# A change to a kernel

A Trainium2 kernel in raw Bass. Each change is traced through the code before it is run; then its result is given, and at the end why.

## The inputs

From the reference program:

~~~python
kernel_name = 'mk_rec_standalone_d1_rec_r8_21c91a'
~~~

The reference program's inputs, by name, type and shape:

~~~text
r_dense: float32 [512, 13]
r_sparse_idx: int32 [512, 26]
L0_rec_emb_tables: float32 [26, 12500, 64]
L0_rec_dw1: float32 [13, 64]
L0_rec_db1: float32 [64]
L0_rec_dw2: float32 [64, 64]
L0_rec_db2: float32 [64]
L0_rec_ow1: float32 [2079, 512]
L0_rec_ob1: float32 [512]
L0_rec_ow2: float32 [512, 256]
L0_rec_ob2: float32 [256]
L0_rec_ow3: float32 [256, 128]
L0_rec_ob3: float32 [128]
L0_rec_ow4: float32 [128, 1]
L0_rec_ob4: float32 [1]
~~~

## The kernel

This version passes the check below.

~~~python
from contextlib import ExitStack
import concourse.bass as bass
from concourse import mybir
B = 512
NF = 26
V = 12500
D = 64
ND = 13
NE = NF + 1
H1, H2, H3 = 512, 256, 128
P = 128
TILES = B // P
FIELD_CHUNKS = NF // 2
QUAD = 32
SLOTS = 7
QUAD_SLOTS = [6, 6, 7, 7]
PLACES = 4 * SLOTS
DENSE_PLACE = SLOTS - 1
IDLE_PLACE = 2 * SLOTS - 1
SPARSE_PLACES = [SLOTS * q + s for q in range(4) for s in range(QUAD_SLOTS[q])]
ONES_ROW = PLACES
CHUNKS = FIELD_CHUNKS + SLOTS
W_GROUP = 2
W_GROUPS = CHUNKS // W_GROUP
EVEN = (FIELD_CHUNKS + 1) // 2
ODD = FIELD_CHUNKS // 2
BANK_FROM = [0, 72, P]
AHEAD = 5
LAYER2_AT = {9: (0, 1), 11: (2,)}
LAG = 2
FIRST, LAST = 0, TILES - 1
PAIR_STEPS = [(0,), (1, 2, 3), (4, 5, 6)]
PARTS = len(PAIR_STEPS)
Z1_STEPS = [(0, 1), (1, 2), (2, 4)]
STEPS = len(Z1_STEPS)
LAYER2_STEPS = [[(0, 0)], [(0, 1), (1, 0), (1, 1)], [(0, 2), (0, 3), (1, 2), (1, 3)]]
DENSE_X, DENSE_W1, DENSE_W2, DENSE_B1, DENSE_B2 = 0, B, B + D, B + 2 * D, B + 2 * D + 1
DENSE_COLS = B + 2 * D + 2
IDENT, OW2, OW3 = 0, P, P + 4 * H2
OW4 = OW3 + 2 * H3
OB2, OB3, OB4 = OW4 + 1, OW4 + 3, OW4 + 4
SMALL_COLS = OW4 + 5
F32 = mybir.dt.float32
I32 = mybir.dt.int32
ACT = mybir.ActivationFunctionType
ALU = mybir.AluOpType
def build(nc, idx, tables, dense_pack, small_pack, w1, out):
    with ExitStack() as ctx:
        def sb(name, shape, dt=F32):
            return ctx.enter_context(nc.sbuf_tensor(name, shape, dt))
        def ps(name, shape):
            return ctx.enter_context(nc.psum_tensor(name, shape, F32))
        def sem(name):
            return ctx.enter_context(nc.semaphore(name))
        idx_raw = sb("idx_raw", [P, TILES, NF], I32)
        idx_wrap = sb("idx_wrap", [P, TILES, NF], I32)
        idx_pos = sb("idx_pos", [P, TILES, NF], I32)
        table_base = sb("table_base", [P, TILES, NF], I32)
        rows = sb("rows", [P, TILES, NF], I32)
        gathered = sb("gathered", [P, NF, D])
        dense_sb = sb("dense_sb", [D, DENSE_COLS])
        small = sb("small", [P, SMALL_COLS])
        dense_h = sb("dense_h", [D, B])
        dense_emb = sb("dense_emb", [D, B])
        w = sb("w", [P, CHUNKS, H1])
        emb = sb("emb", [P, P, PLACES])
        pairs = sb("pairs", [P, SLOTS, P])
        z1 = sb("z1", [P, H1])
        z1t = sb("z1t", [P, H1 // P, P])
        z2t = sb("z2t", [P, H2 // P, P])
        z3t = sb("z3t", [P, P])
        y = sb("y", [1, B])
        ident = small[:, IDENT:IDENT + P]
        ow2 = small[:, OW2:OW2 + 4 * H2].rearrange("p (k n) -> p k n", k=4)
        ow3 = small[:, OW3:OW3 + 2 * H3].rearrange("p (k n) -> p k n", k=2)
        ow4 = small[:, OW4:OW4 + 1]
        turned = [ps(f"turned{i}", [P, 512]) for i in range(2)]
        acc = ps("acc", [P, H1])
        inter = [ps(f"inter{i}", [P, 512]) for i in range(2)]
        bank_a, bank_b, bank_c = (ps(f"bank_{x}", [P, 512]) for x in "abc")
        dense_mm1, dense_mm2 = bank_a[0:D, :], bank_b[0:D, :]
        z1_turned = [bank_a[:, 0:P], bank_b[:, 0:P], bank_c[:, 0:2 * P]]
        z2_ps = [bank_a[:, 0:P], bank_b[:, 0:P]]
        z3_ps = inter[0][:, 0:P]
        y_ps = inter[1][0:1, 0:P]
        idx_in = sem("idx_in")
        later_idx_in = sem("later_idx_in")
        base_made = sem("base_made")
        idx_step = sem("idx_step")
        rows_ready = sem("rows_ready")
        rows_done = sem("rows_done")
        dense_in = sem("dense_in")
        small_in = sem("small_in")
        w_in = [sem(f"w_in{i}") for i in range(W_GROUPS)]
        dense_mm = sem("dense_mm")
        dense_act = sem("dense_act")
        ones_set = sem("ones_set")
        chunk_in = [sem(f"chunk_in{c}") for c in range(FIELD_CHUNKS)]
        chunk_free = sem("chunk_free")
        even_kept = sem("even_kept")
        odd_kept = sem("odd_kept")
        pe_went_on = sem("pe_went_on")
        dense_placed = sem("dense_placed")
        inter_done = sem("inter_done")
        moved_act = sem("moved_act")
        moved_dve = sem("moved_dve")
        acc_done = sem("acc_done")
        z1_done = sem("z1_done")
        z1_turn = sem("z1_turn")
        z1t_done = sem("z1t_done")
        z2_mm = sem("z2_mm")
        z2_act = sem("z2_act")
        z2_dve = sem("z2_dve")
        z3_mm = sem("z3_mm")
        z3_act = sem("z3_act")
        y_mm = sem("y_mm")
        y_done = sem("y_done")
        y_out = sem("y_out")
        block = ctx.enter_context(nc.Block())
        def place(s):
            return SPARSE_PLACES[s]
        def move(copy, k, quads):
            b0, b1 = BANK_FROM[k:k + 2]
            for j in quads:
                for q in range(4):
                    top = QUAD_SLOTS[q]
                    src = inter[k][QUAD * j:QUAD * j + PLACES, 0:(b1 - b0) // 4 * PLACES] \
                        .rearrange("p (n g) -> p n g", g=PLACES)[:, :, SLOTS * q:SLOTS * q + top]
                    dst = pairs[QUAD * q:QUAD * q + PLACES, 0:top, b0:b1] \
                        .rearrange("p s (n j) -> p n s j", j=4)[:, :, :, j]
                    last = copy(dst, src)
            return last
        @block.sync
        def _(sp):
            sp.dma_start(idx_raw[:, 0:1, :], idx[:, 0:1, :]).then_inc(idx_in, 16)
            sp.dma_start(idx_raw[:, 1:TILES, :], idx[:, 1:TILES, :]).then_inc(later_idx_in, 16)
            for g in range(W_GROUPS):
                groups = slice(g * W_GROUP, (g + 1) * W_GROUP)
                sp.dma_start(w[:, groups, :], w1[:, groups, :]).then_inc(w_in[g], 16)
            sp.wait_ge(y_done, TILES)
            sp.dma_start(out, y[:]).then_inc(y_out, 16)
            sp.wait_ge(y_out, 16)
        @block.gpsimd
        def _(pool):
            nc.gpsimd.iota(table_base[:], pattern=[[0, TILES], [V, NF]], base=0,
                           channel_multiplier=0).then_inc(base_made, 1)
            for t in range(TILES):
                pool.wait_ge(rows_ready if t == 0 else rows_done, 1)
                if t:
                    pool.wait_ge(chunk_free, (t + 1) * FIELD_CHUNKS)
                    pool.wait_ge(inter_done, 2 * t)
                for s in range(NF):
                    pool.indirect_dma_start(
                        out=gathered[:, s, :], out_offset=None, in_=tables,
                        in_offset=bass.IndirectOffsetOnAxis(ap=rows[:, t, s:s + 1], axis=0),
                    ).then_inc(chunk_in[s // 2], 16)
        @block.tensor
        def _(pe):
            pe.sem_inc(chunk_free, FIELD_CHUNKS)
            pe.wait_ge(dense_in, 16)
            nc.tensor.matmul(dense_mm1, dense_sb[0:ND, DENSE_W1:DENSE_W1 + D],
                             dense_sb[0:ND, DENSE_X:DENSE_X + B], start=True, stop=True).then_inc(dense_mm, 1)
            pe.wait_ge(dense_act, 1)
            nc.tensor.matmul(dense_mm2, dense_sb[:, DENSE_W2:DENSE_W2 + D],
                             dense_h[:], start=True, stop=True).then_inc(dense_mm, 1)
            pe.wait_ge(small_in, 16)
            def kept(t, c, more):
                if c % 2 == 0:
                    pe.wait_ge(even_kept, t * EVEN + c // 2 + more)
                else:
                    pe.wait_ge(odd_kept, t * ODD + c // 2 + more)
            def turn(t, c, first=False):
                pe.wait_ge(chunk_in[c], t * 32 + 32)
                if c >= 2 or not first:
                    kept(t, c, 0)
                nc.tensor.transpose(turned[c % 2][:, 0:P], gathered[:, 2 * c:2 * c + 2, :]
                                    .rearrange("p f d -> p (f d)"), ident).then_inc(chunk_free, 1)
            def field_product(t, c, first=False):
                kept(t, c, 1)
                if first and c % W_GROUP == 0:
                    pe.wait_ge(w_in[c // W_GROUP], 16)
                nc.tensor.matmul(acc[:], emb[:, :, place(2 * c)], w[:, c, :], start=(c == 0), stop=False)
            def interactions(t):
                kept(t, FIELD_CHUNKS - 1, 1)
                kept(t, FIELD_CHUNKS - 2, 1)
                pe.wait_ge(dense_placed, t + 1)
                pe.sem_inc(pe_went_on, 1)
                for k in range(2):
                    for b in range(BANK_FROM[k], BANK_FROM[k + 1]):
                        j, n = b % 4, (b - BANK_FROM[k]) // 4
                        mm = nc.tensor.matmul(inter[k][QUAD * j:QUAD * j + PLACES, n * PLACES:(n + 1) * PLACES],
                                              emb[0:D, b, :], emb[0:D, b, :], start=True, stop=True)
                    mm.then_inc(inter_done, 1)
            def pair_product(t, part, first=False):
                if part == 0:
                    pe.wait_ge(moved_act, t * 2 + 2)
                    pe.wait_ge(moved_dve, t * 2 + 2)
                    if first:
                        for g in range((FIELD_CHUNKS + 1) // W_GROUP, W_GROUPS):
                            pe.wait_ge(w_in[g], 16)
                for slot in PAIR_STEPS[part]:
                    last = slot == SLOTS - 1
                    mm = nc.tensor.matmul(acc[:], pairs[:, slot, :], w[:, FIELD_CHUNKS + slot, :],
                                          start=False, stop=last)
                if last:
                    mm.then_inc(acc_done, 1)
            def z1_to_features(t):
                for step, (k0, k1) in enumerate(Z1_STEPS):
                    pe.wait_ge(z1_done, t * STEPS + step + 1)
                    for k in range(k0, k1):
                        mm = nc.tensor.transpose(z1_turned[step][:, (k - k0) * P:(k - k0 + 1) * P],
                                                 z1[:, k * P:(k + 1) * P], ident)
                    mm.then_inc(z1_turn, 1)
            def layer2(t, steps=range(STEPS)):
                for step in steps:
                    pe.wait_ge(z1t_done, t * STEPS + step + 1)
                    for m, k in LAYER2_STEPS[step]:
                        mm = nc.tensor.matmul(z2_ps[m], ow2[:, k, m * P:(m + 1) * P],
                                              z1t[:, k, :], start=(k == 0), stop=(k == H1 // P - 1))
                        if k == H1 // P - 1:
                            mm.then_inc(z2_mm, 1)
            def layer3(t):
                pe.wait_ge(z2_act, t + 1)
                nc.tensor.matmul(z3_ps, ow3[:, 0, :], z2t[:, 0, :], start=True, stop=False)
                pe.wait_ge(z2_dve, t + 1)
                nc.tensor.matmul(z3_ps, ow3[:, 1, :], z2t[:, 1, :], start=False, stop=True) \
                  .then_inc(z3_mm, 1)
            def layer4(t):
                pe.wait_ge(z3_act, t + 1)
                nc.tensor.matmul(y_ps, ow4, z3t[:], start=True, stop=True).then_inc(y_mm, 1)
            for c in range(AHEAD):
                turn(0, c, first=True)
            for c in range(AHEAD):
                field_product(0, c, first=True)
            def tile(t, first=False, last=False):
                for c in range(AHEAD, FIELD_CHUNKS):
                    turn(t, c)
                    if c - LAG >= AHEAD:
                        field_product(t, c - LAG, first)
                    if last and c in LAYER2_AT:
                        layer2(t - 1, LAYER2_AT[c])
                held = FIELD_CHUNKS - (2 if last else 1)
                for c in range(FIELD_CHUNKS - LAG, held):
                    field_product(t, c, first)
                interactions(t)
                for c in range(held, FIELD_CHUNKS):
                    field_product(t, c, first)
                if not first and not last:
                    layer2(t - 1)
                for part in range(PARTS):
                    if not last:
                        turn(t + 1, part)
                    pair_product(t, part, first)
                if not last:
                    turn(t + 1, PARTS)
                if not first:
                    layer3(t - 1)
                z1_to_features(t)
                if not last:
                    field_product(t + 1, 0)
                    for c in range(PARTS + 1, AHEAD):
                        turn(t + 1, c)
                    field_product(t + 1, 1)
                if not first:
                    layer4(t - 1)
                if not last:
                    for c in range(2, AHEAD):
                        field_product(t + 1, c)
            tile(FIRST, first=True)
            with pe.Fori(FIRST + 1, LAST) as t:
                tile(t)
            tile(LAST, last=True)
            layer2(LAST)
            layer3(LAST)
            layer4(LAST)
        @block.scalar
        def _(act):
            act.dma_start(dense_sb[:], dense_pack).then_inc(dense_in, 16)
            act.dma_start(small[:], small_pack).then_inc(small_in, 16)
            act.wait_ge(dense_in, 16)
            act.wait_ge(dense_mm, 1)
            nc.scalar.activation(dense_h[:], dense_mm1, ACT.Relu,
                                 bias=dense_sb[:, DENSE_B1:DENSE_B1 + 1]).then_inc(dense_act, 1)
            act.wait_ge(dense_mm, 2)
            nc.scalar.activation(dense_emb[:], dense_mm2, ACT.Relu,
                                 bias=dense_sb[:, DENSE_B2:DENSE_B2 + 1]).then_inc(dense_act, 1)
            def keep(t, c):
                bank = turned[c % 2]
                act.wait_ge(chunk_free, t * FIELD_CHUNKS + FIELD_CHUNKS + c + 1)
                nc.scalar.activation(emb[:, :, place(2 * c)], bank[:, 0:P], ACT.Copy)
                nc.scalar.activation(emb[0:D, :, place(2 * c + 1)], bank[D:P, 0:P], ACT.Copy) \
                  .then_inc(even_kept, 1)
            def dense_place(t):
                tile = bass.ds(t * P, P)
                nc.scalar.activation(emb[0:D, :, DENSE_PLACE], dense_emb[:, tile], ACT.Copy)
                nc.scalar.activation(pairs[0:D, SLOTS - 1, :], dense_emb[:, tile], ACT.Copy).then_inc(dense_placed, 1)
            def moves(t):
                for k in range(2):
                    act.wait_ge(inter_done, t * 2 + k + 1)
                    move(lambda dst, src: nc.scalar.activation(dst, src, ACT.Copy), k, (0, 1)) \
                        .then_inc(moved_act, 1)
            def z1_relu(t):
                act.wait_ge(acc_done, t + 1)
                for k0, k1 in Z1_STEPS:
                    nc.scalar.activation(z1[:, k0 * P:k1 * P], acc[:, k0 * P:k1 * P], ACT.Relu).then_inc(z1_done, 1)
            def z2_relu(t):
                act.wait_ge(z2_mm, t * 2 + 1)
                nc.scalar.activation(z2t[:, 0, :], z2_ps[0], ACT.Relu,
                                     bias=small[:, OB2:OB2 + 1]).then_inc(z2_act, 1)
            def z3_relu(t):
                act.wait_ge(z3_mm, t + 1)
                nc.scalar.activation(z3t[:], z3_ps, ACT.Relu,
                                     bias=small[:, OB3:OB3 + 1]).then_inc(z3_act, 1)
            def tile(t, first=False, last=False):
                for c in range(AHEAD + AHEAD % 2, FIELD_CHUNKS, 2):
                    keep(t, c)
                if last:
                    z2_relu(t - 1)
                moves(t)
                if not first and not last:
                    z2_relu(t - 1)
                if not last:
                    for c in range(0, PARTS, 2):
                        keep(t + 1, c)
                z1_relu(t)
                if not first:
                    z3_relu(t - 1)
                if not last:
                    for c in range(PARTS + PARTS % 2, AHEAD, 2):
                        keep(t + 1, c)
                    dense_place(t + 1)
            act.wait_ge(ones_set, 2)
            act.wait_ge(dense_act, 2)
            dense_place(FIRST)
            for c in range(0, AHEAD, 2):
                keep(0, c)
            tile(FIRST, first=True)
            with act.Fori(FIRST + 1, LAST) as t:
                tile(t)
            tile(LAST, last=True)
            z2_relu(LAST)
            z3_relu(LAST)
        @block.vector
        def _(dve):
            dve.wait_ge(idx_in, 16)
            def row_numbers(n, tiles, to, done):
                nc.vector.tensor_scalar(idx_wrap[:, tiles, :], idx_raw[:, tiles, :], 0, V, ALU.is_lt, ALU.mult) \
                  .then_inc(idx_step, 1)
                dve.wait_ge(idx_step, n + 1)
                nc.vector.scalar_tensor_tensor(idx_pos[:, tiles, :], idx_raw[:, tiles, :], -V,
                                               idx_wrap[:, tiles, :], ALU.max, ALU.add).then_inc(idx_step, 1)
                dve.wait_ge(idx_step, n + 2)
                dve.wait_ge(base_made, 1)
                nc.vector.scalar_tensor_tensor(to, idx_pos[:, tiles, :], V - 1, table_base[:, tiles, :],
                                               ALU.min, ALU.add).then_inc(done, 1)
            row_numbers(0, slice(0, 1), rows[:, 0:1, :], rows_ready)
            dve.wait_ge(later_idx_in, 16)
            row_numbers(2, slice(1, TILES), rows[:, 1:TILES, :], rows_done)
            nc.vector.memset(pairs[:], 1.0).then_inc(ones_set, 1)
            nc.vector.memset(emb[:, :, IDLE_PLACE], 0.0).then_inc(ones_set, 1)
            dve.wait_ge(small_in, 16)
            def keep(t, c):
                bank = turned[c % 2]
                dve.wait_ge(chunk_free, t * FIELD_CHUNKS + FIELD_CHUNKS + c + 1)
                nc.vector.tensor_copy(emb[:, :, place(2 * c)], bank[:, 0:P])
                nc.vector.tensor_copy(emb[0:D, :, place(2 * c + 1)], bank[D:P, 0:P]).then_inc(odd_kept, 1)
            def moves(t):
                for k in range(2):
                    dve.wait_ge(inter_done, t * 2 + k + 1)
                    move(nc.vector.tensor_copy, k, (2, 3)).then_inc(moved_dve, 1)
            def z1_features(t):
                for step, (k0, k1) in enumerate(Z1_STEPS):
                    dve.wait_ge(z1_turn, t * STEPS + step + 1)
                    nc.vector.tensor_copy(z1t[:, k0:k1, :], z1_turned[step].rearrange("p (k b) -> p k b", b=P)) \
                      .then_inc(z1t_done, 1)
            def z2_relu(t):
                dve.wait_ge(z2_mm, t * 2 + 2)
                nc.vector.tensor_scalar(z2t[:, 1, :], z2_ps[1], small[:, OB2 + 1:OB2 + 2], 0.0,
                                        ALU.add, ALU.max).then_inc(z2_dve, 1)
            def outputs(t):
                dve.wait_ge(y_mm, t + 1)
                nc.vector.tensor_scalar(y[:, bass.ds(t * P, P)], y_ps, small[0:1, OB4:OB4 + 1], None,
                                        ALU.add).then_inc(y_done, 1)
            def tile(t, first=False, last=False):
                for c in range(AHEAD + 1 - AHEAD % 2, FIELD_CHUNKS, 2):
                    keep(t, c)
                if last:
                    z2_relu(t - 1)
                moves(t)
                if not first and not last:
                    z2_relu(t - 1)
                if not last:
                    for c in range(1, PARTS, 2):
                        keep(t + 1, c)
                z1_features(t)
                if not last:
                    for c in range(PARTS + 1 - PARTS % 2, AHEAD, 2):
                        keep(t + 1, c)
                if not first:
                    outputs(t - 1)
            for c in range(1, AHEAD, 2):
                keep(0, c)
            tile(FIRST, first=True)
            with dve.Fori(FIRST + 1, LAST) as t:
                tile(t)
            tile(LAST, last=True)
            z2_relu(LAST)
            outputs(LAST)
def lay_out(inputs):
    import numpy as np
    def given(name):
        return np.asarray(inputs[name])
    ow1 = given("L0_rec_ow1")
    w1 = np.zeros((P, CHUNKS, H1), ow1.dtype)
    fields = ow1[D:NE * D].reshape(FIELD_CHUNKS, P, H1)
    w1[:, 0:FIELD_CHUNKS] = fields.transpose(1, 0, 2)
    places = [DENSE_PLACE, *SPARSE_PLACES]
    for g in range(1, NE):
        q, slot = divmod(places[g], SLOTS)
        for f in range(g):
            pair = NE * D + f * NE - f * (f + 1) // 2 + g - f - 1
            w1[QUAD * q + places[f], FIELD_CHUNKS + slot] = ow1[pair]
    w1[0:D, CHUNKS - 1] = ow1[0:D]
    w1[ONES_ROW, FIELD_CHUNKS] = given("L0_rec_ob1")
    dense_pack = np.zeros((D, DENSE_COLS), ow1.dtype)
    dense_pack[0:ND, DENSE_X:DENSE_X + B] = given("r_dense").T
    dense_pack[0:ND, DENSE_W1:DENSE_W1 + D] = given("L0_rec_dw1")
    dense_pack[:, DENSE_W2:DENSE_W2 + D] = given("L0_rec_dw2")
    dense_pack[:, DENSE_B1] = given("L0_rec_db1")
    dense_pack[:, DENSE_B2] = given("L0_rec_db2")
    small = np.zeros((P, SMALL_COLS), ow1.dtype)
    small[:, IDENT:IDENT + P] = np.eye(P, dtype=ow1.dtype)
    small[:, OW2:OW2 + 4 * H2] = given("L0_rec_ow2").reshape(4, P, H2).transpose(1, 0, 2).reshape(P, -1)
    small[:, OW3:OW3 + 2 * H3] = given("L0_rec_ow3").reshape(2, P, H3).transpose(1, 0, 2).reshape(P, -1)
    small[:, OW4:OW4 + 1] = given("L0_rec_ow4")
    small[:, OB2:OB2 + 2] = given("L0_rec_ob2").reshape(2, P).T
    small[:, OB3] = given("L0_rec_ob3")
    small[0, OB4] = given("L0_rec_ob4")[0]
    idx = given("r_sparse_idx").reshape(TILES, P, NF).transpose(1, 0, 2)
    return {
        "idx": np.ascontiguousarray(idx),
        "tables": given("L0_rec_emb_tables").reshape(NF * V, D),
        "dense_pack": dense_pack,
        "small_pack": small,
        "w1": w1,
    }
def kernel(**inputs):
    import concourse.bacc as bacc
    from concourse.bass_utils import run_bass_kernel_spmd
    nc = bacc.Bacc("TRN2", target_bir_lowering=False, num_devices=1)
    arrays = lay_out(inputs)
    args = [nc.dram_tensor(name, a.shape, mybir.dt.from_np(a.dtype), kind="ExternalInput").ap()
            for name, a in arrays.items()]
    out = nc.dram_tensor("out", (1, B), F32, kind="ExternalOutput").ap()
    build(nc, *args, out)
    got = run_bass_kernel_spmd(nc, [arrays], core_ids=[0])
    return got.results[0]["out"].reshape(B, 1)
~~~

## The check

Each version is built for the chip and then run in the instruction-level simulator with its race detector on. The run must end, and the outputs must be finite and agree with the reference within bounds. A version can fail by a data race, a semaphore race, a deadlock, NaN or inf, wrong values, a read of memory that it has not written, or a refusal by the build. The simulator fills memory that was never written with NaN and refuses most reads of bytes that still belong to an earlier tile. The race detector takes semaphore waits and drains, with what follows from them, as order. Queue order serves between TensorE's matmuls and transposes, except in the row-tile case below; on another engine it does not order a compute instruction's write after an earlier compute instruction's read, whatever the distance. It also counts as data races, when nothing orders them, two engines on one PSUM bank and 32-partition quadrant, reads included; two matmuls from different row tiles of one tiling mode into one bank and quadrant; and two Pool instructions in which different Q7 cores both read or both write the same 16 partitions, the cores being counted from each operand's start partition. A wait on an engine's compute instruction covers its earlier compute instructions. Most reads of SBUF or PSUM bytes last written under another tensor's name are refused, padding included.

## Change 1, to the kernel above

~~~diff
--- before.py
+++ after.py
@@ -10,29 +10,27 @@
 H1, H2, H3 = 512, 256, 128
 P = 128
 TILES = B // P
+LAST = TILES - 1
 FIELD_CHUNKS = NF // 2
 QUAD = 32
+GROUPS = [(0, 4), (4, 8), (8, 12), (12, 13)]
+NG = len(GROUPS)
 SLOTS = 7
 QUAD_SLOTS = [6, 6, 7, 7]
 PLACES = 4 * SLOTS
 DENSE_PLACE = SLOTS - 1
 IDLE_PLACE = 2 * SLOTS - 1
-SPARSE_PLACES = [SLOTS * q + s for q in range(4) for s in range(QUAD_SLOTS[q])]
+EVEN_PLACE = 2 * SLOTS
+ODD_PLACES = [0, 1, 2, 3, 7, 8, 9, 10, 4, 5, 11, 12, 27]
 ONES_ROW = PLACES
 CHUNKS = FIELD_CHUNKS + SLOTS
-W_GROUP = 2
+W_GROUP = 4
 W_GROUPS = CHUNKS // W_GROUP
-EVEN = (FIELD_CHUNKS + 1) // 2
-ODD = FIELD_CHUNKS // 2
 BANK_FROM = [0, 72, P]
-AHEAD = 5
-LAYER2_AT = {9: (0, 1), 11: (2,)}
-LAG = 2
-FIRST, LAST = 0, TILES - 1
-PAIR_STEPS = [(0,), (1, 2, 3), (4, 5, 6)]
-PARTS = len(PAIR_STEPS)
+EARLY = LAST * P
 Z1_STEPS = [(0, 1), (1, 2), (2, 4)]
 STEPS = len(Z1_STEPS)
+K1 = H1 // P
 LAYER2_STEPS = [[(0, 0)], [(0, 1), (1, 0), (1, 1)], [(0, 2), (0, 3), (1, 2), (1, 3)]]
 DENSE_X, DENSE_W1, DENSE_W2, DENSE_B1, DENSE_B2 = 0, B, B + D, B + 2 * D, B + 2 * D + 1
 DENSE_COLS = B + 2 * D + 2
@@ -44,6 +42,8 @@
 I32 = mybir.dt.int32
 ACT = mybir.ActivationFunctionType
 ALU = mybir.AluOpType
+def place(field):
+    return EVEN_PLACE + field // 2 if field % 2 == 0 else ODD_PLACES[field // 2]
 def build(nc, idx, tables, dense_pack, small_pack, w1, out):
     with ExitStack() as ctx:
         def sb(name, shape, dt=F32):
@@ -66,9 +66,9 @@
         emb = sb("emb", [P, P, PLACES])
         pairs = sb("pairs", [P, SLOTS, P])
         z1 = sb("z1", [P, H1])
-        z1t = sb("z1t", [P, H1 // P, P])
-        z2t = sb("z2t", [P, H2 // P, P])
-        z3t = sb("z3t", [P, P])
+        z1t = sb("z1t", [P, K1, B])
+        z2t = sb("z2t", [P, H2 // P, B])
+        z3t = sb("z3t", [P, B])
         y = sb("y", [1, B])
         ident = small[:, IDENT:IDENT + P]
         ow2 = small[:, OW2:OW2 + 4 * H2].rearrange("p (k n) -> p k n", k=4)
@@ -79,10 +79,6 @@
         inter = [ps(f"inter{i}", [P, 512]) for i in range(2)]
         bank_a, bank_b, bank_c = (ps(f"bank_{x}", [P, 512]) for x in "abc")
         dense_mm1, dense_mm2 = bank_a[0:D, :], bank_b[0:D, :]
-        z1_turned = [bank_a[:, 0:P], bank_b[:, 0:P], bank_c[:, 0:2 * P]]
-        z2_ps = [bank_a[:, 0:P], bank_b[:, 0:P]]
-        z3_ps = inter[0][:, 0:P]
-        y_ps = inter[1][0:1, 0:P]
         idx_in = sem("idx_in")
         later_idx_in = sem("later_idx_in")
         base_made = sem("base_made")
@@ -95,11 +91,10 @@
         dense_mm = sem("dense_mm")
         dense_act = sem("dense_act")
         ones_set = sem("ones_set")
-        chunk_in = [sem(f"chunk_in{c}") for c in range(FIELD_CHUNKS)]
-        chunk_free = sem("chunk_free")
-        even_kept = sem("even_kept")
-        odd_kept = sem("odd_kept")
-        pe_went_on = sem("pe_went_on")
+        group_in = [sem(f"group_in{g}") for g in range(NG)]
+        group_turned = sem("group_turned")
+        kept_act = sem("kept_act")
+        kept_dve = sem("kept_dve")
         dense_placed = sem("dense_placed")
         inter_done = sem("inter_done")
         moved_act = sem("moved_act")
@@ -117,8 +112,24 @@
         y_done = sem("y_done")
         y_out = sem("y_out")
         block = ctx.enter_context(nc.Block())
-        def place(s):
-            return SPARSE_PLACES[s]
+        def evens(g):
+            c0, c1 = GROUPS[g]
+            return emb[:, :, EVEN_PLACE + c0:EVEN_PLACE + c1].rearrange("p b c -> p c b")
+        def odds(g):
+            c0, c1 = GROUPS[g]
+            if g == 2:
+                return emb[0:D, :, 0:2 * SLOTS].rearrange("p b (h s) -> p h s b", s=SLOTS)[:, :, 4:6, :]
+            first = ODD_PLACES[c0]
+            return emb[0:D, :, first:first + c1 - c0].rearrange("p b c -> p c b")
+        def turned_odds(g):
+            c0, c1 = GROUPS[g]
+            bank = turned[g % 2][D:P, 0:(c1 - c0) * P]
+            if g == 2:
+                return bank.rearrange("p (h s b) -> p h s b", h=2, s=2)
+            return bank.rearrange("p (c b) -> p c b", b=P)
+        def turned_all(g):
+            c0, c1 = GROUPS[g]
+            return turned[g % 2][:, 0:(c1 - c0) * P].rearrange("p (c b) -> p c b", b=P)
         def move(copy, k, quads):
             b0, b1 = BANK_FROM[k:k + 2]
             for j in quads:
@@ -137,26 +148,27 @@
             for g in range(W_GROUPS):
                 groups = slice(g * W_GROUP, (g + 1) * W_GROUP)
                 sp.dma_start(w[:, groups, :], w1[:, groups, :]).then_inc(w_in[g], 16)
-            sp.wait_ge(y_done, TILES)
+            sp.wait_ge(y_done, 2)
             sp.dma_start(out, y[:]).then_inc(y_out, 16)
             sp.wait_ge(y_out, 16)
         @block.gpsimd
         def _(pool):
             nc.gpsimd.iota(table_base[:], pattern=[[0, TILES], [V, NF]], base=0,
                            channel_multiplier=0).then_inc(base_made, 1)
+            pool.wait_ge(rows_ready, 1)
             for t in range(TILES):
-                pool.wait_ge(rows_ready if t == 0 else rows_done, 1)
+                if t == 1:
+                    pool.wait_ge(rows_done, 1)
                 if t:
-                    pool.wait_ge(chunk_free, (t + 1) * FIELD_CHUNKS)
                     pool.wait_ge(inter_done, 2 * t)
-                for s in range(NF):
-                    pool.indirect_dma_start(
-                        out=gathered[:, s, :], out_offset=None, in_=tables,
-                        in_offset=bass.IndirectOffsetOnAxis(ap=rows[:, t, s:s + 1], axis=0),
-                    ).then_inc(chunk_in[s // 2], 16)
+                for g, (c0, c1) in enumerate(GROUPS):
+                    for s in range(2 * c0, 2 * c1):
+                        pool.indirect_dma_start(
+                            out=gathered[:, s, :], out_offset=None, in_=tables,
+                            in_offset=bass.IndirectOffsetOnAxis(ap=rows[:, t, s:s + 1], axis=0),
+                        ).then_inc(group_in[g], 16)
         @block.tensor
         def _(pe):
-            pe.sem_inc(chunk_free, FIELD_CHUNKS)
             pe.wait_ge(dense_in, 16)
             nc.tensor.matmul(dense_mm1, dense_sb[0:ND, DENSE_W1:DENSE_W1 + D],
                              dense_sb[0:ND, DENSE_X:DENSE_X + B], start=True, stop=True).then_inc(dense_mm, 1)
@@ -164,115 +176,90 @@
             nc.tensor.matmul(dense_mm2, dense_sb[:, DENSE_W2:DENSE_W2 + D],
                              dense_h[:], start=True, stop=True).then_inc(dense_mm, 1)
             pe.wait_ge(small_in, 16)
-            def kept(t, c, more):
-                if c % 2 == 0:
-                    pe.wait_ge(even_kept, t * EVEN + c // 2 + more)
-                else:
-                    pe.wait_ge(odd_kept, t * ODD + c // 2 + more)
-            def turn(t, c, first=False):
-                pe.wait_ge(chunk_in[c], t * 32 + 32)
-                if c >= 2 or not first:
-                    kept(t, c, 0)
-                nc.tensor.transpose(turned[c % 2][:, 0:P], gathered[:, 2 * c:2 * c + 2, :]
-                                    .rearrange("p f d -> p (f d)"), ident).then_inc(chunk_free, 1)
-            def field_product(t, c, first=False):
-                kept(t, c, 1)
-                if first and c % W_GROUP == 0:
-                    pe.wait_ge(w_in[c // W_GROUP], 16)
-                nc.tensor.matmul(acc[:], emb[:, :, place(2 * c)], w[:, c, :], start=(c == 0), stop=False)
+            def turn(t, g):
+                c0, c1 = GROUPS[g]
+                pe.wait_ge(group_in[g], (t + 1) * 2 * (c1 - c0) * 16)
+                for c in range(c0, c1):
+                    mm = nc.tensor.transpose(turned[g % 2][:, (c - c0) * P:(c - c0 + 1) * P],
+                                             gathered[:, 2 * c:2 * c + 2, :].rearrange("p f d -> p (f d)"), ident)
+                mm.then_inc(group_turned, 1)
+            def kept(t, g):
+                pe.wait_ge(kept_dve if g % 2 else kept_act, t * 2 + g // 2 + 1)
+            def field_products(t, g):
+                kept(t, g)
+                if t == 0:
+                    pe.wait_ge(w_in[g], 16)
+                for c in range(*GROUPS[g]):
+                    nc.tensor.matmul(acc[:], emb[:, :, place(2 * c)], w[:, c, :], start=(c == 0), stop=False)
             def interactions(t):
-                kept(t, FIELD_CHUNKS - 1, 1)
-                kept(t, FIELD_CHUNKS - 2, 1)
                 pe.wait_ge(dense_placed, t + 1)
-                pe.sem_inc(pe_went_on, 1)
+                kept(t, 3)
                 for k in range(2):
                     for b in range(BANK_FROM[k], BANK_FROM[k + 1]):
                         j, n = b % 4, (b - BANK_FROM[k]) // 4
                         mm = nc.tensor.matmul(inter[k][QUAD * j:QUAD * j + PLACES, n * PLACES:(n + 1) * PLACES],
                                               emb[0:D, b, :], emb[0:D, b, :], start=True, stop=True)
                     mm.then_inc(inter_done, 1)
-            def pair_product(t, part, first=False):
-                if part == 0:
-                    pe.wait_ge(moved_act, t * 2 + 2)
-                    pe.wait_ge(moved_dve, t * 2 + 2)
-                    if first:
-                        for g in range((FIELD_CHUNKS + 1) // W_GROUP, W_GROUPS):
-                            pe.wait_ge(w_in[g], 16)
-                for slot in PAIR_STEPS[part]:
-                    last = slot == SLOTS - 1
-                    mm = nc.tensor.matmul(acc[:], pairs[:, slot, :], w[:, FIELD_CHUNKS + slot, :],
-                                          start=False, stop=last)
-                if last:
-                    mm.then_inc(acc_done, 1)
-            def z1_to_features(t):
-                for step, (k0, k1) in enumerate(Z1_STEPS):
-                    pe.wait_ge(z1_done, t * STEPS + step + 1)
+            def pair_product(t):
+                if t == 0:
+                    pe.wait_ge(w_in[W_GROUPS - 1], 16)
+                pe.wait_ge(moved_act, t + 1)
+                pe.wait_ge(moved_dve, t + 1)
+                for s in range(SLOTS):
+                    mm = nc.tensor.matmul(acc[:], pairs[:, s, :], w[:, FIELD_CHUNKS + s, :],
+                                          start=False, stop=(s == SLOTS - 1))
+                mm.then_inc(acc_done, 1)
+            def z1_to_features(t, steps, banks):
+                for step, (k0, k1) in enumerate(steps):
+                    pe.wait_ge(z1_done, t + step + 1)
                     for k in range(k0, k1):
-                        mm = nc.tensor.transpose(z1_turned[step][:, (k - k0) * P:(k - k0 + 1) * P],
+                        mm = nc.tensor.transpose(banks[step][:, (k - k0) * P:(k - k0 + 1) * P],
                                                  z1[:, k * P:(k + 1) * P], ident)
                     mm.then_inc(z1_turn, 1)
-            def layer2(t, steps=range(STEPS)):
-                for step in steps:
-                    pe.wait_ge(z1t_done, t * STEPS + step + 1)
-                    for m, k in LAYER2_STEPS[step]:
-                        mm = nc.tensor.matmul(z2_ps[m], ow2[:, k, m * P:(m + 1) * P],
-                                              z1t[:, k, :], start=(k == 0), stop=(k == H1 // P - 1))
-                        if k == H1 // P - 1:
+            def layer2(samples, done, steps, banks):
+                n = samples.stop - samples.start
+                for step, products in enumerate(steps):
+                    pe.wait_ge(z1t_done, done + step + 1)
+                    for m, k in products:
+                        mm = nc.tensor.matmul(banks[m][:, 0:n], ow2[:, k, m * P:(m + 1) * P],
+                                              z1t[:, k, samples], start=(k == 0), stop=(k == K1 - 1))
+                        if k == K1 - 1:
                             mm.then_inc(z2_mm, 1)
-            def layer3(t):
-                pe.wait_ge(z2_act, t + 1)
-                nc.tensor.matmul(z3_ps, ow3[:, 0, :], z2t[:, 0, :], start=True, stop=False)
-                pe.wait_ge(z2_dve, t + 1)
-                nc.tensor.matmul(z3_ps, ow3[:, 1, :], z2t[:, 1, :], start=False, stop=True) \
+            def layer3(samples, half, bank):
+                n = samples.stop - samples.start
+                pe.wait_ge(z2_act, half + 1)
+                nc.tensor.matmul(bank[:, 0:n], ow3[:, 0, :], z2t[:, 0, samples], start=True, stop=False)
+                pe.wait_ge(z2_dve, half + 1)
+                nc.tensor.matmul(bank[:, 0:n], ow3[:, 1, :], z2t[:, 1, samples], start=False, stop=True) \
                   .then_inc(z3_mm, 1)
-            def layer4(t):
-                pe.wait_ge(z3_act, t + 1)
-                nc.tensor.matmul(y_ps, ow4, z3t[:], start=True, stop=True).then_inc(y_mm, 1)
-            for c in range(AHEAD):
-                turn(0, c, first=True)
-            for c in range(AHEAD):
-                field_product(0, c, first=True)
-            def tile(t, first=False, last=False):
-                for c in range(AHEAD, FIELD_CHUNKS):
-                    turn(t, c)
-                    if c - LAG >= AHEAD:
-                        field_product(t, c - LAG, first)
-                    if last and c in LAYER2_AT:
-                        layer2(t - 1, LAYER2_AT[c])
-                held = FIELD_CHUNKS - (2 if last else 1)
-                for c in range(FIELD_CHUNKS - LAG, held):
-                    field_product(t, c, first)
+            def layer4(samples, half, bank):
+                n = samples.stop - samples.start
+                pe.wait_ge(z3_act, half + 1)
+                nc.tensor.matmul(bank[0:1, 0:n], ow4, z3t[:, samples], start=True, stop=True).then_inc(y_mm, 1)
+            early, late = slice(0, EARLY), slice(EARLY, B)
+            for t in range(TILES):
+                turn(t, 0)
+                if t == LAST:
+                    layer2(early, LAST - 1, [[(m, k) for m in range(2) for k in range(K1)]], (bank_a, bank_b))
+                field_products(t, 0)
+                turn(t, 1)
+                if t == LAST:
+                    layer3(early, 0, bank_c)
+                field_products(t, 1)
+                turn(t, 2)
+                if t == LAST:
+                    layer4(early, 0, bank_a)
+                field_products(t, 2)
+                turn(t, 3)
                 interactions(t)
-                for c in range(held, FIELD_CHUNKS):
-                    field_product(t, c, first)
-                if not first and not last:
-                    layer2(t - 1)
-                for part in range(PARTS):
-                    if not last:
-                        turn(t + 1, part)
-                    pair_product(t, part, first)
-                if not last:
-                    turn(t + 1, PARTS)
-                if not first:
-                    layer3(t - 1)
-                z1_to_features(t)
-                if not last:
-                    field_product(t + 1, 0)
-                    for c in range(PARTS + 1, AHEAD):
-                        turn(t + 1, c)
-                    field_product(t + 1, 1)
-                if not first:
-                    layer4(t - 1)
-                if not last:
-                    for c in range(2, AHEAD):
-                        field_product(t + 1, c)
-            tile(FIRST, first=True)
-            with pe.Fori(FIRST + 1, LAST) as t:
-                tile(t)
-            tile(LAST, last=True)
-            layer2(LAST)
-            layer3(LAST)
-            layer4(LAST)
+                field_products(t, 3)
+                pair_product(t)
+                if t < LAST:
+                    z1_to_features(t, [(0, K1)], [bank_c])
+            z1_to_features(LAST, Z1_STEPS, (bank_a, bank_b, bank_c))
+            layer2(late, LAST, LAYER2_STEPS, (bank_a, bank_b))
+            layer3(late, 1, turned[0])
+            layer4(late, 1, turned[1])
         @block.scalar
         def _(act):
             act.dma_start(dense_sb[:], dense_pack).then_inc(dense_in, 16)
@@ -284,66 +271,53 @@
             act.wait_ge(dense_mm, 2)
             nc.scalar.activation(dense_emb[:], dense_mm2, ACT.Relu,
                                  bias=dense_sb[:, DENSE_B2:DENSE_B2 + 1]).then_inc(dense_act, 1)
-            def keep(t, c):
-                bank = turned[c % 2]
-                act.wait_ge(chunk_free, t * FIELD_CHUNKS + FIELD_CHUNKS + c + 1)
-                nc.scalar.activation(emb[:, :, place(2 * c)], bank[:, 0:P], ACT.Copy)
-                nc.scalar.activation(emb[0:D, :, place(2 * c + 1)], bank[D:P, 0:P], ACT.Copy) \
-                  .then_inc(even_kept, 1)
+            act.wait_ge(small_in, 16)
+            def keep(t, g):
+                act.wait_ge(group_turned, t * NG + g + 1)
+                nc.scalar.activation(evens(g), turned_all(g), ACT.Copy)
+                nc.scalar.activation(odds(g), turned_odds(g), ACT.Copy).then_inc(kept_act, 1)
             def dense_place(t):
-                tile = bass.ds(t * P, P)
+                tile = slice(t * P, (t + 1) * P)
                 nc.scalar.activation(emb[0:D, :, DENSE_PLACE], dense_emb[:, tile], ACT.Copy)
                 nc.scalar.activation(pairs[0:D, SLOTS - 1, :], dense_emb[:, tile], ACT.Copy).then_inc(dense_placed, 1)
             def moves(t):
                 for k in range(2):
                     act.wait_ge(inter_done, t * 2 + k + 1)
-                    move(lambda dst, src: nc.scalar.activation(dst, src, ACT.Copy), k, (0, 1)) \
-                        .then_inc(moved_act, 1)
-            def z1_relu(t):
+                    last = move(lambda dst, src: nc.scalar.activation(dst, src, ACT.Copy), k, (0, 1))
+                last.then_inc(moved_act, 1)
+            def z1_relu(t, steps):
                 act.wait_ge(acc_done, t + 1)
-                for k0, k1 in Z1_STEPS:
+                for k0, k1 in steps:
                     nc.scalar.activation(z1[:, k0 * P:k1 * P], acc[:, k0 * P:k1 * P], ACT.Relu).then_inc(z1_done, 1)
-            def z2_relu(t):
-                act.wait_ge(z2_mm, t * 2 + 1)
-                nc.scalar.activation(z2t[:, 0, :], z2_ps[0], ACT.Relu,
+            def z2_relu(samples, half, bank):
+                act.wait_ge(z2_mm, half * 2 + 1)
+                nc.scalar.activation(z2t[:, 0, samples], bank[:, 0:samples.stop - samples.start], ACT.Relu,
                                      bias=small[:, OB2:OB2 + 1]).then_inc(z2_act, 1)
-            def z3_relu(t):
-                act.wait_ge(z3_mm, t + 1)
-                nc.scalar.activation(z3t[:], z3_ps, ACT.Relu,
+            def z3_relu(samples, half, bank):
+                act.wait_ge(z3_mm, half + 1)
+                nc.scalar.activation(z3t[:, samples], bank[:, 0:samples.stop - samples.start], ACT.Relu,
                                      bias=small[:, OB3:OB3 + 1]).then_inc(z3_act, 1)
-            def tile(t, first=False, last=False):
-                for c in range(AHEAD + AHEAD % 2, FIELD_CHUNKS, 2):
-                    keep(t, c)
-                if last:
-                    z2_relu(t - 1)
-                moves(t)
-                if not first and not last:
-                    z2_relu(t - 1)
-                if not last:
-                    for c in range(0, PARTS, 2):
-                        keep(t + 1, c)
-                z1_relu(t)
-                if not first:
-                    z3_relu(t - 1)
-                if not last:
-                    for c in range(PARTS + PARTS % 2, AHEAD, 2):
-                        keep(t + 1, c)
-                    dense_place(t + 1)
+            early, late = slice(0, EARLY), slice(EARLY, B)
             act.wait_ge(ones_set, 2)
             act.wait_ge(dense_act, 2)
-            dense_place(FIRST)
-            for c in range(0, AHEAD, 2):
-                keep(0, c)
-            tile(FIRST, first=True)
-            with act.Fori(FIRST + 1, LAST) as t:
-                tile(t)
-            tile(LAST, last=True)
-            z2_relu(LAST)
-            z3_relu(LAST)
+            dense_place(0)
+            for t in range(TILES):
+                keep(t, 0)
+                if t == LAST:
+                    z2_relu(early, 0, bank_a)
+                keep(t, 2)
+                if t == LAST:
+                    z3_relu(early, 0, bank_c)
+                moves(t)
+                z1_relu(t, Z1_STEPS if t == LAST else [(0, K1)])
+                if t < LAST:
+                    dense_place(t + 1)
+            z2_relu(late, 1, bank_a)
+            z3_relu(late, 1, turned[0])
         @block.vector
         def _(dve):
             dve.wait_ge(idx_in, 16)
-            def row_numbers(n, tiles, to, done):
+            def row_numbers(n, tiles, done):
                 nc.vector.tensor_scalar(idx_wrap[:, tiles, :], idx_raw[:, tiles, :], 0, V, ALU.is_lt, ALU.mult) \
                   .then_inc(idx_step, 1)
                 dve.wait_ge(idx_step, n + 1)
@@ -351,61 +325,51 @@
                                                idx_wrap[:, tiles, :], ALU.max, ALU.add).then_inc(idx_step, 1)
                 dve.wait_ge(idx_step, n + 2)
                 dve.wait_ge(base_made, 1)
-                nc.vector.scalar_tensor_tensor(to, idx_pos[:, tiles, :], V - 1, table_base[:, tiles, :],
-                                               ALU.min, ALU.add).then_inc(done, 1)
-            row_numbers(0, slice(0, 1), rows[:, 0:1, :], rows_ready)
+                nc.vector.scalar_tensor_tensor(rows[:, tiles, :], idx_pos[:, tiles, :], V - 1,
+                                               table_base[:, tiles, :], ALU.min, ALU.add).then_inc(done, 1)
+            row_numbers(0, slice(0, 1), rows_ready)
             dve.wait_ge(later_idx_in, 16)
-            row_numbers(2, slice(1, TILES), rows[:, 1:TILES, :], rows_done)
+            row_numbers(2, slice(1, TILES), rows_done)
             nc.vector.memset(pairs[:], 1.0).then_inc(ones_set, 1)
             nc.vector.memset(emb[:, :, IDLE_PLACE], 0.0).then_inc(ones_set, 1)
             dve.wait_ge(small_in, 16)
-            def keep(t, c):
-                bank = turned[c % 2]
-                dve.wait_ge(chunk_free, t * FIELD_CHUNKS + FIELD_CHUNKS + c + 1)
-                nc.vector.tensor_copy(emb[:, :, place(2 * c)], bank[:, 0:P])
-                nc.vector.tensor_copy(emb[0:D, :, place(2 * c + 1)], bank[D:P, 0:P]).then_inc(odd_kept, 1)
+            def keep(t, g):
+                dve.wait_ge(group_turned, t * NG + g + 1)
+                nc.vector.tensor_copy(evens(g), turned_all(g))
+                nc.vector.tensor_copy(odds(g), turned_odds(g)).then_inc(kept_dve, 1)
             def moves(t):
                 for k in range(2):
                     dve.wait_ge(inter_done, t * 2 + k + 1)
-                    move(nc.vector.tensor_copy, k, (2, 3)).then_inc(moved_dve, 1)
-            def z1_features(t):
-                for step, (k0, k1) in enumerate(Z1_STEPS):
-                    dve.wait_ge(z1_turn, t * STEPS + step + 1)
-                    nc.vector.tensor_copy(z1t[:, k0:k1, :], z1_turned[step].rearrange("p (k b) -> p k b", b=P)) \
+                    last = move(nc.vector.tensor_copy, k, (2, 3))
+                last.then_inc(moved_dve, 1)
+            def z1_features(t, steps, banks):
+                for step, (k0, k1) in enumerate(steps):
+                    dve.wait_ge(z1_turn, t + step + 1)
+                    nc.vector.tensor_copy(z1t[:, k0:k1, t * P:(t + 1) * P],
+                                          banks[step][:, 0:(k1 - k0) * P].rearrange("p (k b) -> p k b", b=P)) \
                       .then_inc(z1t_done, 1)
-            def z2_relu(t):
-                dve.wait_ge(z2_mm, t * 2 + 2)
-                nc.vector.tensor_scalar(z2t[:, 1, :], z2_ps[1], small[:, OB2 + 1:OB2 + 2], 0.0,
-                                        ALU.add, ALU.max).then_inc(z2_dve, 1)
-            def outputs(t):
-                dve.wait_ge(y_mm, t + 1)
-                nc.vector.tensor_scalar(y[:, bass.ds(t * P, P)], y_ps, small[0:1, OB4:OB4 + 1], None,
-                                        ALU.add).then_inc(y_done, 1)
-            def tile(t, first=False, last=False):
-                for c in range(AHEAD + 1 - AHEAD % 2, FIELD_CHUNKS, 2):
-                    keep(t, c)
-                if last:
-                    z2_relu(t - 1)
+            def z2_relu(samples, half, bank):
+                dve.wait_ge(z2_mm, half * 2 + 2)
+                nc.vector.tensor_scalar(z2t[:, 1, samples], bank[:, 0:samples.stop - samples.start],
+                                        small[:, OB2 + 1:OB2 + 2], 0.0, ALU.add, ALU.max).then_inc(z2_dve, 1)
+            def outputs(samples, half, bank):
+                dve.wait_ge(y_mm, half + 1)
+                nc.vector.tensor_scalar(y[:, samples], bank[0:1, 0:samples.stop - samples.start],
+                                        small[0:1, OB4:OB4 + 1], None, ALU.add).then_inc(y_done, 1)
+            early, late = slice(0, EARLY), slice(EARLY, B)
+            for t in range(TILES):
+                if t == LAST:
+                    z2_relu(early, 0, bank_b)
+                keep(t, 1)
+                if t == LAST:
+                    outputs(early, 0, bank_a)
+                keep(t, 3)
                 moves(t)
-                if not first and not last:
-                    z2_relu(t - 1)
-                if not last:
-                    for c in range(1, PARTS, 2):
-                        keep(t + 1, c)
-                z1_features(t)
-                if not last:
-                    for c in range(PARTS + 1 - PARTS % 2, AHEAD, 2):
-                        keep(t + 1, c)
-                if not first:
-                    outputs(t - 1)
-            for c in range(1, AHEAD, 2):
-                keep(0, c)
-            tile(FIRST, first=True)
-            with dve.Fori(FIRST + 1, LAST) as t:
-                tile(t)
-            tile(LAST, last=True)
-            z2_relu(LAST)
-            outputs(LAST)
+                if t < LAST:
+                    z1_features(t, [(0, K1)], [bank_c])
+            z1_features(LAST, Z1_STEPS, (bank_a, bank_b, bank_c))
+            z2_relu(late, 1, bank_b)
+            outputs(late, 1, turned[1])
 def lay_out(inputs):
     import numpy as np
     def given(name):
@@ -414,7 +378,7 @@
     w1 = np.zeros((P, CHUNKS, H1), ow1.dtype)
     fields = ow1[D:NE * D].reshape(FIELD_CHUNKS, P, H1)
     w1[:, 0:FIELD_CHUNKS] = fields.transpose(1, 0, 2)
-    places = [DENSE_PLACE, *SPARSE_PLACES]
+    places = [DENSE_PLACE, *(place(s) for s in range(NF))]
     for g in range(1, NE):
         q, slot = divmod(places[g], SLOTS)
         for f in range(g):
~~~

### Trace

**Step 1. The diff, hunk by hunk.**
- Constants: `GROUPS` of 4, 4, 4 and 1 chunks; `EVEN_PLACE`=14; `ODD_PLACES`; `W_GROUP`=4, so 5 weight groups; `EARLY`=384; `place` becomes a module function.
- Buffers: `z1t`, `z2t`, `z3t` grow to 512 samples; the PSUM aliases `z1_turned`, `z2_ps`, `z3_ps`, `y_ps` go.
- Semaphores: `group_in[4]`, `group_turned`, `kept_act`, `kept_dve` replace `chunk_in`, `chunk_free`, `even_kept`, `odd_kept`, `pe_went_on`.
- Helpers `evens`, `odds`, `turned_odds`, `turned_all`: views of `emb` and `turned`.
- SP: waits `y_done` for 2. Pool: gathers count into `group_in[g]`; reuse waits only on `inter_done`.
- PE: static loop; layers 2 to 4 run once for 384 samples, once for 128.
- ACT and DVE: group keeps, one `moved_*` increment per tile, new banks for the last layers.
- `lay_out`: places come from `place(s)`.

**Step 2. Places.** Do they tile the 28 places once? Even fields take 14..26; odd fields take 0-3, 7-10, 4, 5, 11, 12, 27; dense is 6 and idle 13. That is 28 distinct places. `odds(0)` is 0:4. `odds(1)` starts at `ODD_PLACES[4]`=7 and covers 7..10. `odds(2)` splits 0:14 as h,s and takes s 4:6, giving 4,5 then 11,12 for chunks 8..11, in the order of `"p (h s b)"`. `odds(3)` is 27:28. The chunk order matches everywhere.

**Step 3. Weights.** Could a pair weight sit where `pairs` holds something else? `lay_out` puts pair (g,f) at row 32q+places[f], slot of g. `move` writes `pairs[32q+p', s]` from place 7q+s, the same product. Slots 6 of q 0 and 1 belong to places 6 and 13, never a g≥1, so rows 0:64 of slot 6 stay for the dense part. Row 28, slot 0 keeps 1.0 from the memset. `w1` chunk c expects the even field in rows 0:64 and the odd in 64:128, which `evens` copies whole. The values agree.

**Step 4. Operands.** `evens(0)` is [128,4,128] with steps 1 and 28, against a contiguous [128,4,128]. `odds(2)` has three free dimensions, p,2,2,128, on ACT only; the Trainium skill's SBUF page describes operands as 4-D layouts with partitions from dim 0, and dim 0 is untouched. PSUM reads start at partition 64 as before. The moving width 384 is below 512, and 384 fp32 is 1536 B of a 2 KiB bank. PSUM totals 2+1+2+3=8 banks. SBUF growth is small.

**Step 5. Weight loads.** `field_products(0,g)` waits `w_in[g]`: chunks 0-3, 4-7, 8-11, 12-15. `pair_product(0)` reads chunks 13..19 and waits `w_in[4]` (16-19); 13-15 came with `w_in[3]`, waited just before. Covered.

**Step 6. Gathers.** Can `group_in[0]` be met by a mixture? Tile 0 adds 8×16=128 and the wait is 128; tile 1 waits 256, tile 3 waits 512. Group 3 gives 32 per tile. Tile t+1's gathers start after `inter_done`≥2(t+1), and PE passed all four `turn(t,g)` waits before those matmuls. Only all increments of one tile can meet a wait. The same wait orders the overwrite of `gathered` after its transposes. Rows come under `rows_ready` at t=0 and `rows_done` from t=1.

**Step 7. The `turned` banks.** `turn` has no wait on keeps; is the bank free?
- `turn(t,2)` into turned[0]: `field_products(t,0)` waited `kept_act`≥2t+1.
- `turn(t,3)` into turned[1]: `kept_dve`≥2t+1 in `field_products(t,1)`.
- `turn(t+1,0)`: `kept_act`≥2t+2 in `field_products(t,2)`.
- `turn(t+1,1)`: `kept_dve`≥2t+2 in `interactions(t)`.

ACT reads only turned[0] and DVE only turned[1] in the keeps. Each group's readers wait `group_turned`≥4t+g+1, after the last transpose of that group. Nothing collides.

**Step 8. `emb` reuse.** Does `keep(1,0)` overwrite places that tile 0 still reads? It waits `group_turned`≥5, set by `turn(1,0)`, after every tile-0 matmul on PE. `dense_place(1)` follows `acc_done`≥1, after `interactions(0)` and `pair_product(0)`. `interactions(t)` needs groups 0 to 3: the first three were waited in `field_products`, group 3 by `kept(t,3)`, dense by `dense_placed`≥t+1. The idle memset precedes ACT through `ones_set` and precedes PE through `kept_dve`.

**Step 9. Moves.** `last` now carries one increment after k=1. `pair_product(t)` waits t+1 on both semaphores, covering k=0 too. ACT reads quadrants 0,1 and DVE 2,3 of a bank, while PE writes the other bank. `inter` reuse in tile t+1 follows those waits. Writes to `pairs` in tile t+1 follow `inter_done`, hence `pair_product(t)`.

**Step 10. acc and z1.** Tiles 0-2 give one `z1_done` each (1,2,3); the last gives 4,5,6, and the waits are t+step+1: 4,5,6. `field_products(t+1,0)` overwrites acc after `z1_done`≥t+1, which covers the whole ACT read. `z1` is rewritten only after `acc_done`≥t+2, past the transposes.

**Step 11. bank_c across tiles.** What orders `z1_to_features(1)` after DVE's `z1_features(0)` read? PE never waits `z1t_done` there. DVE runs `keep(1,1)` after `z1_features(0)`, and PE waits `kept_dve`≥3 in `field_products(1,1)`. The check counts such a wait as covering earlier instructions, so the read is ordered. The same holds for tile 2 with `kept_dve`≥5.

**Step 12. Early layers, t=3.** `layer2` waits `z1t_done`≥3, the third copy. bank_a and bank_b last held the dense products, read before `dense_placed`. Increments of `z2_mm` are 1 (m=0) and 2 (m=1); ACT waits 1 on bank_a, DVE waits 2 on bank_b. `layer3` into bank_c follows the `z1t_done`≥3 wait. `layer4` into bank_a follows `z2_act`≥1 from `layer3`. For `z1_to_features(3)`: bank_a was read by `outputs(early)`, which precedes `keep(3,3)`, covered by `kept_dve`≥8; bank_b is covered by `z2_dve`≥1; bank_c by `z3_act`≥1.

**Step 13. Deadlock at t=3?** ACT order: keep 0, z2 (`z2_mm` 1), keep 2 (`group_turned` 15), z3. PE does `turn(3,2)` before `layer4`, so keep 2 can proceed and then z3 feeds `layer4`. DVE order: z2, keep 1 (14), outputs (`y_mm` 1), keep 3 (16). PE issues `layer3` before `field_products(3,1)` and needs only ACT's and DVE's z2 reads. `turn(3,3)` follows `layer4`. No cycle.

**Step 14. Late layers.** z1_turn and z1t_done run 4,5,6. `layer2(late,3)` step 0 writes bank_a after 4 and step 1 writes bank_b after 5, so each bank has been copied out. Waits on `z2_mm` are 3 and 4, on `z2_act` and `z2_dve` 2. turned[0] and turned[1] were read by keep 2 and keep 3 of tile 3, long waited. `y_done` reaches 2 after both halves of `y` are written; SP waits 2.

**Step 15. Weighing.** No fault was found. The riskiest new access is the rewriting of bank_c in tiles 1 and 2, with no direct wait on its reader; `pe.wait_ge(kept_dve ...)` in `kept` closes it. Next is the three-dimensional `odds(2)` view, which maps correctly. The forecast is that the version passes.

Verdict before the run: it passes the check (chance of passing: 92 in 100).

### Result

The version passed the check.

## Why change 1 passed

A near version failed with a data race:

~~~text
PsumBankConflict: PSUM bank conflict (core 0): PE WRITE(bank_a) and the earlier DVE READ(bank_a) both use PSUM bank 5, partitions 0-31, and nothing orders them: the earlier instruction is DVE instruction #93 and engine PE is only synchronized with DVE instructions through #92.
[cut]
~~~

From that version to this one:

~~~diff
--- before.py
+++ after.py
@@ -362,8 +362,8 @@
                     z2_relu(early, 0, bank_b)
                 keep(t, 1)
+                if t == LAST:
+                    outputs(early, 0, bank_a)
                 keep(t, 3)
                 moves(t)
-                if t == LAST:
-                    outputs(early, 0, bank_a)
                 if t < LAST:
                     z1_features(t, [(0, K1)], [bank_c])
~~~

The easiest place to break was `bank_a` in the last tile. It serves `layer4(early, 0, bank_a)`, is read by DVE in `outputs(early, 0, bank_a)`, and is then rewritten by `z1_to_features(LAST, Z1_STEPS, (bank_a, bank_b, bank_c))`. PE has no wait on `y_done`.

The order comes from DVE's sequence: `outputs` stands before `keep(t, 3)`. The increment of that keep brings `kept_dve` to 8, and PE waits for 8 through `kept(t, 3)` in `interactions(3)`. By the check's stated rule, a wait on an engine's compute instruction covers its earlier compute instructions, so the read is ordered.

The near version put `outputs` after `moves(t)`. The last DVE wait of PE before the transposes is then `moved_dve` at 4, met by the last move and not by the later `outputs`. The message says exactly this: PE is synchronized through DVE instruction #92, while the read is #93. The message gives no source lines, but a count of the DVE compute instructions does: 8 before the tiles, 21 in each of tiles 0 to 2, and 1 + 2 + 2 + 16 in tile 3 through `moves`, which makes 92, so #92 is the last move and #93 is `outputs`. PE's later wait on `z1_done` reaches ACT's work and carries nothing past #92. The PSUM page says that two engines on one bank and quadrant at once raise a hardware error, so the near fault is a real hazard; no chip run is shown.

The trace in hindsight. The forecast was right. Step 12 decided it: it orders the `bank_a` read by placing `outputs(early)` before `keep(3,3)`, "covered by `kept_dve`≥8". The count holds: 3·2 + 1 + 1 = 8. Step 15 ranked `bank_c` as riskiest, whereas the near run broke on `bank_a`.

Step 9 is false in one clause: "Writes to `pairs` in tile t+1 follow `inter_done`". `dense_place(t + 1)` also writes `pairs[0:D, SLOTS - 1, :]`, before that tile's `inter_done` waits; it is ordered by `acc_done`≥t+1 in `z1_relu(t)`, as step 8 notes.

No step rested on left-out lines. The pass settles the deadlock question of step 13 and the operand views of step 4 for the build and simulator.

To carry over. When a PSUM bank is reused and its reader has no direct wait from the next writer, find the last increment on a compute instruction of the reader's engine that the writer awaits, and check that the read is issued before that increment, recounting the wait's value.
